# A change to a kernel

A Trainium2 kernel in raw Bass. Each change is traced through the code before it is run; then its result is given, and at the end why.

## The inputs

From the reference program:

~~~python
kernel_name = 'mk_macaron_d1_jaxref_r4_0318c1'
_drawn_inputs = setup_inputs
def setup_inputs(seed: int=0):
    np.random.seed(seed)
    _w = jnp.asarray
    def _L0_attn_setup():
        import jax, jax.numpy as jnp
        import numpy as np
        NUM_HEADS = 16
        ROPE_BASE = 10000.0
        QK_GAIN_INIT = 12.0
        EPS = 1e-06
        ROPE_MASK = jnp.asarray(np.tile([1.0, 0.0], NUM_HEADS // 2), dtype=jnp.float32)
        def _rope_cos_sin(seqlen, head_dim, dtype):
            half = head_dim // 2
            inv_freq = ROPE_BASE ** (-jnp.arange(0, half, dtype=jnp.float32) / half)
            theta = jnp.arange(seqlen, dtype=jnp.float32)[:, None] * inv_freq[None, :]
            return (jnp.cos(theta).astype(dtype), jnp.sin(theta).astype(dtype))
        def _apply_rope(t, cos, sin):
            d2 = t.shape[-1] // 2
            t1, t2 = (t[..., :d2], t[..., d2:])
            c = cos[None, :, None, :]
            s = sin[None, :, None, :]
            return jnp.concatenate([t1 * c - t2 * s, t1 * s + t2 * c], axis=-1)
        def _unit_norm(t):
            return t * jax.lax.rsqrt(jnp.sum(t * t, axis=-1, keepdims=True) + EPS)
        key = jax.random.key(seed)
        k0, k1, k2 = jax.random.split(key, 3)
        B, S, Dm = (2, 512, 512)
        x = jax.random.normal(k0, (B, S, Dm), dtype=jnp.float32)
        w_qkv = jax.random.normal(k1, (Dm, 3 * Dm), dtype=jnp.float32) * Dm ** (-0.5)
        w_out = jax.random.normal(k2, (Dm, Dm), dtype=jnp.float32) * Dm ** (-0.5)
        q_gain = jnp.full((NUM_HEADS,), QK_GAIN_INIT, dtype=jnp.float32)
        return {'x': x, 'w_qkv': w_qkv, 'w_out': w_out, 'q_gain': q_gain}
    _L0_attn_in = _L0_attn_setup()
    def _L0_ffn_setup():
        import jax, jax.numpy as jnp
        import numpy as np
        DIM_IN = 512
        DIM_HIDDEN = 2048
        key = jax.random.key(seed)
        k_x, k_g, k_u, k_d = jax.random.split(key, 4)
        s_in = 1.0 / np.sqrt(DIM_IN)
        s_hid = 1.0 / np.sqrt(DIM_HIDDEN)
        x = jax.random.normal(k_x, (4, 512, DIM_IN), dtype=jnp.float32)
        w_gate = jax.random.uniform(k_g, (DIM_HIDDEN, DIM_IN), jnp.float32, -s_in, s_in)
        w_up = jax.random.uniform(k_u, (DIM_HIDDEN, DIM_IN), jnp.float32, -s_in, s_in)
        w_down = jax.random.uniform(k_d, (DIM_IN, DIM_HIDDEN), jnp.float32, -s_hid, s_hid)
        return {'x': x, 'w_gate': w_gate, 'w_up': w_up, 'w_down': w_down}
    _L0_ffn_in = _L0_ffn_setup()
    _d = {'L0_attn_x': _L0_attn_in['x'], 'L0_attn_w_qkv': _L0_attn_in['w_qkv'], 'L0_attn_w_out': _L0_attn_in['w_out'], 'L0_attn_q_gain': _L0_attn_in['q_gain'], 'L0_ffn_w_gate': _L0_ffn_in['w_gate'], 'L0_ffn_w_up': _L0_ffn_in['w_up'], 'L0_ffn_w_down': _L0_ffn_in['w_down']}
    _x0 = _d['L0_attn_x']
    _d['L0_attn_x'] = jax.random.normal(jax.random.fold_in(jax.random.key(seed), 1), (8, 512, 512), dtype=_x0.dtype)
    del _x0
    return _d
def setup_inputs(seed=0):
    import zlib
    import numpy as np
    out = dict(_drawn_inputs(seed))
    spreads = {'L0_attn_q_gain': (12.0, 0.2)}
    factors = {}
    for name, (base, spread) in spreads.items():
        noise = np.random.default_rng([zlib.crc32(name.encode()), seed]).standard_normal(out[name].shape)
        drawn = base * np.exp(spread * noise) if base else spread * noise
        out[name] = jnp.asarray(drawn.astype(out[name].dtype))
    for name, factor in factors.items():
        out[name] = (out[name] * factor).astype(out[name].dtype)
    return out
~~~

## The kernel

This version passes the check below. Parts that the changes do not touch are left out, as marked.

~~~python
import concourse.bass as bass
from concourse import mybir
from concourse.alu_op_type import AluOpType as ALU
ACT = mybir.ActivationFunctionType
AX_X = mybir.AxisListType.X
RMAX = bass.bass_isa.ReduceOp.max
F32, F16, BF16, I32 = mybir.dt.float32, mybir.dt.float16, mybir.dt.bfloat16, mybir.dt.int32
P = 128
B, S, D, H = 8, 512, 512, 16
HD = D // H
HID = 2048
KC = D // P
TT = S // P
HC = HID // P
HH = H // 2
TH = S // 2
GH = 4
ST = 3 * HD
MR = 2 * GH
# ... lines 20 to 23 left out
LEAST = 2.0 ** -60
MASKED = -1e36
EXP_BITS = 0x7F800000
LN2 = 0.6931471805599453
def build(nc, x, w_qkv, w_out, q_gain, w_gate, w_up, w_down, rope, out):
    def sb(name, cols, dt):
        return nc.alloc_sbuf_tensor(name, [P, cols], dt)
    WG = sb("WG", 2 * KC * HID, F16)[:, :].rearrange("p (s k n) -> p s k n", s=2, k=KC)
    WU = sb("WU", 2 * KC * HID, F16)[:, :].rearrange("p (s k n) -> p s k n", s=2, k=KC)
    WD = sb("WD", 2 * HC * D, F16)[:, :].rearrange("p (s k n) -> p s k n", s=2, k=HC)
# ... lines 34 to 36 left out
    for name, words in (("xa", TT * D), ("xt", KC * S), ("ffn", 2 * TH + 2 * TH), ("xn", D), ("qt", HH * S // 2),
# ... lines 38 to 49 left out
    xa = words("xa").rearrange("p (t d) -> p t d", t=TT)
    xb = words("xb").rearrange("p (t d) -> p t d", t=TT)
    X = [xa, xb]
# ... lines 53 to 72 left out
    FAR = HC - 2
# ... lines 74 to 76 left out
    RAW = [arena[:, 2048 * (i + 1):2048 * (i + 2)].rearrange("p (i d) -> p i d", i=4) for i in range(4)]
    wide = WQ.rearrange("p s k n -> p (s k n)").bitcast(F32), WO.rearrange("p s k n -> p (s k n)").bitcast(F32)
    WD32 = [wide[q // 3][:, q % 3 * 4 * D:(q % 3 + 1) * 4 * D].rearrange("p (k n) -> p k n", n=D) for q in range(4)]
    assert at - KC * 3 * D >= place["work"][0] and place["kt"][0] + place["kt"][1] >= place["qt"][0] + D + FAR * TH
    RAWQ = arena[:, at - KC * 3 * D:at].rearrange("p (k n) -> p k n", k=KC)
    WDflat = WD.rearrange("p s k n -> p (s k n)").bitcast(F32)
    RAWD = [WDflat[:, HID * i:HID * (i + 1)] for i in range(4)]
    RAWO = words("xb")
    ident = sb("ident", P, F32)
    ident16 = sb("ident16", P, F16)
    identb = sb("identb", P, BF16)
    maskq = sb("maskq", P, BF16)
    ropet = sb("ropet", TT * 64, F32)
    ropev = ropet[:, :].rearrange("p (t c) -> p t c", t=TT)
    gain = sb("gain", 5 * H, F32)
# ... lines 92 to 98 stand in the diff
    qmax = sb("qmax", KC, F32)
    pick = sb("pick", GH, F32)
    dmax = sb("dmax", HC, F32)
    pgs = sb("pgs", HC, F32)
    gmax = sb("gmax", 3, F32)
    gall = sb("gall", 3, F32)
    gpow = sb("gpow", 3, F32)
    grec = sb("grec", 3, F32)
    gscale = sb("gscale", 3, F32)
    unscale = sb("unscale", 4, F32)
    stat = sb("stat", 6 * TT, F32)
    mv = sb("mv", 2 * TT, F32)
    var2 = sb("var2", TT, F32)
# ... lines 112 to 116 left out
    mneg = sb("mneg", TT * HH, F32)
    mst = sb("mst", TT * MR, F16)
    yrec = sb("yrec", GH * TT, F32)
    lnbias = sb("lnbias", 1, F32)
    psum = nc.alloc_psum_tensor("psum", [P, 8 * 512], F32)
    def ps(b, a=0, n=512):
        return psum[:, b * 512 + a:b * 512 + a + n]
    def ps16(b):
        return psum[:, b * 512:(b + 1) * 512].bitcast(F16)
    def wd_bank(m):
        return (0, 1, 2, 6, 7)[m % 5]
    QSEG = {3: 0, 2: 512, 0: 896, 1: 1024}
    KSEG = {0: 0, 1: 512, 3: 896, 2: 1024}
    QBANKS, KBANKS = ((3,), (2, 0), (1,)), ((0,), (1, 3), (2,))
    PCOLS = (slice(0, 512), slice(512, SW))
    OUT_BANK = (2, 0, 1, 2)
    names = """c_in raw0 raw1 raw2 raw3 down_in qkv_in out_in c_made wscaled wsent w_tr w_hi w_lo
        dn_tr dn_st gmax_in gmax_all scales wd_hi wd_lo sel_done pro_hi pro_lo dve_pro pool_pro
        x_in0 x_in1 stored0 stored1 x1_done x2_done out_ready var_ready rstd_ready xn_done xt_ps xt_hi xt_lo
        qk_ps v_ps qs_done sq_done vhi_done vlo_done ssq_ready r_ready qn_done rope_done
        st_hi st_lo qt_ps kt_ps qt_ev kt_ev s1_ps smax_done mst_done mt_ps mt_copied mrow_done
        s2_ps exp_done cut_done phi_done plo_done pv_ps y_read ynorm_done yt_ps yt_hi yt_lo op_ps
        gu_ps tanh_done a_done gated h_hi h_lo down_done dve_chain pool_chain"""
    s = {n: nc.alloc_semaphore(n) for n in names.split()}
    STEPS = 2 * HC
    PARK = nc.dram_tensor("park", (2, TH, D), F32, kind="Internal").ap()
    EARLY, LATER = (2, 0, 1), (B - 3, 1, 0)
    HALVES = [(0, 0, 0), (0, 0, 1), EARLY, (1, 0, 0), (1, 0, 1), (0, 1, 0), (0, 1, 1), (2, 0, 0)]
    for b in range(3, B):
        HALVES += [h for h in ((b - 2, 1, 0), (b - 2, 1, 1), (b, 0, 0), (b, 0, 1)) if h != LATER]
    HALVES += [(B - 2, 1, 0), (B - 2, 1, 1), LATER, (B - 1, 1, 0), (B - 1, 1, 1)]
    steps = [(b, f, HC * th + c) for b, f, th in HALVES for c in range(HC)]
    place_of_step = {step: j for j, step in enumerate(steps)}
# ... lines 150 to 152 left out
        p, th = slot(b, u, t // 2)
        return X[p][:, 2 * th + t % 2, :]
    def xt_of(b, u, t):
        p, th = slot(b, u, t // 2)
        return XT[p][:, :, :, th * TH + t % 2 * P:th * TH + (t % 2 + 1) * P]
    def ffn_units(j):
# ... lines 159 to 162 left out
        units = [gate, up, down] if i % HC == 0 else [down, gate, up]
        if HC < j <= n:
            units[0] = units[0] + [("gated", j - 1)]
            units[1] = units[1] + [("parts", j - 1)]
        if down and i % HC == HC - 1:
# ... lines 168 to 171 left out
    def order():
        o = []
        pieces = []
        for j in range(HC):
            pieces += [[("gate", j)] + [("gated", j - 1)] * (j > 0), [("up", j)] + [("parts", j - 1)] * (j > 0)]
        pieces += [[("down", 0), ("gated", HC - 1)], [("down", 1), ("parts", HC - 1)]] + [[("down", j)] for j in range(2, HC - 2)]
        pieces += [piece for j in range(HC, len(steps) + 2) for piece in ffn_units(j)]
# ... lines 179 to 185 left out
        def put(*stages):
            if goal["count"] is not None:
                return
            for stage in stages:
                seen[stage] = at[0]
                o.append(stage)
                held[0] = stage[0] == "values" or held[0] and stage[0] != "y out"
        def normalize(after, b, u, tiles):
            stage = {}
            for i, t in enumerate(tiles):
                for n, name in zip(PACE, ("stats", "norm", "turn", "split")):
                    stage.setdefault(3 * i + n, []).append((name, b, u, t))
            for n in range(max(stage) + 1):
                side.append((after, sorted(stage.get(n, []), key=lambda x: ("split", "turn", "norm", "stats").index(x[0]))))
        def next_side():
            _, stages = side.pop(0)
            put(*stages)
            turned[:] = [stage for stage in stages if stage[0] == "turn"]
        def beside():
            if side and at[0] >= side[0][0] and not (held[0] and "turn" in [name for name, *_ in side[0][1]]):
                next_side()
        def piece(light=True):
            if at[0] == len(pieces) or goal["count"] is not None:
                return
            for name, j in [stage for stage in pieces[at[0]] if stage[0] == "gate"]:
                b, f, i = steps[j]
                while i % HC == 0 and ("split", b, 2 * f, 2 * (i // HC) + 1) not in seen:
                    next_side()
            put(*pieces[at[0]])
            at[0] += 1
            if later and at[0] >= later[0][0]:
                put(later.pop(0)[1])
            for name, j in [stage for stage in pieces[at[0] - 1] if stage[0] == "residual"]:
                b, f, i = steps[j]
                th = i // HC
                tiles = (2 * th, 2 * th + 1)
                if (b, f, th) == EARLY:
                    put(("store", "x1", b, th))
                    later.append((at[0] + 3, ("load", "x", 1, 1)))
# ... lines 225 to 227 left out
                else:
                    put(("store", "out", b, th))
                    after = {(0, 1): (2, 1, 1), (B - 2, 0): (B - 3, 2, 0)}.get((b, th), (b + 2, 0, th))
                    if after[0] < B and (b, f, th) != LATER:
                        later.append((at[0] + 3, ("load", ("x", "x1", "x2")[after[1]], after[0], after[2])))
# ... lines 233 to 244 left out
        def bank3(*stages):
            while turned and goal["count"] is None:
                piece()
            put(*stages)
# ... lines 249 to 251 left out
        def projections(b, hf, w):
            for t in range(TT + 1):
                if t < TT:
                    until(("split", b, 1, t))
                    put(("qkv", b, hf, t))
                if t:
                    put(("unit", b, hf, t - 1))
                if t < TT:
                    put(("qk out", b, hf, t))
                fill(w["qk"] if t else w["qk first"])
                if t == 0 and hf:
                    bank3(("y turn", b, 0, 1))
                if t < TT:
                    put(("v out", b, hf, t))
                if t == TT:
                    fill(w["ends"])
                if t:
                    put(("stack", b, hf, t - 1))
                    fill(w["stack"])
                    bank3(("stack turn", b, hf, t - 1), ("stack out", b, hf, t - 1))
# ... lines 272 to 274 left out
        def maxima(b, hf, h, w):
            put(("scores max", b, hf, h))
            for bank in range(3):
                fill(w, False)
                put(("row max", b, hf, h, bank))
        def max_group(b, hf, g, w):
            put(("maxima", b, hf, g))
            fill(w["maxima"])
            bank3(("max rows", b, hf, g))
            fill(w["max rows"])
            put(("max rows copy", b, hf, g))
        def heads(b, hf, w):
# ... lines 287 to 289 left out
            for h in range(HH):
                put(("scores", b, hf, h), ("exp", b, hf, h, 0))
                fill(w["scores"])
                put(("exp", b, hf, h, 1))
# ... lines 294 to 296 left out
                put(("exp high", b, hf, h, 0))
                if h:
                    put(("y out", b, hf, h - 1))
                fill(w["high"])
                put(("exp high", b, hf, h, 1))
                if h:
                    put(("y norm", b, hf, h - 1))
                put(("exp low", b, hf, h, 0))
                fill(w["low"], False)
                put(("exp low", b, hf, h, 1))
                if h == GH:
                    bank3(("y turn", b, hf, 0))
# ... lines 309 to 314 left out
            if hf == 0:
                bank3(("values", b, hf, HH - 1))
                fill(w["end values"])
                put(("y out", b, hf, HH - 1), ("y norm", b, hf, HH - 1))
        def out(b, w):
            put(("out part", b, 0))
            bank3(("values", b, 1, HH - 1))
            fill(w["out 0"])
            put(("y out", b, 1, HH - 1), ("y norm", b, 1, HH - 1), ("out part", b, 1))
            fill(w["out 1"])
            bank3(("y turn", b, 1, 1))
            put(("out part", b, 2))
            fill(w["out 2"])
            for t in range(TT - 1):
                put(("out", b, t), ("out residual", b, t))
            fill(w["out 3"])
            if goal["count"] is None:
                normalize(at[0], b, 2, (0, 1) if b != B - 3 else (2, 3))
            put(("out part", b, TT - 1), ("out", b, TT - 1), ("out residual", b, TT - 1))
            if b == B - 3:
                put(("store", "x2", b, 0))
                if goal["count"] is None:
                    later.append((at[0] + 3, ("load", "x", B - 1, 0)))
        def attention(b):
            w = FEW if b in SHORT else MANY
            for hf in range(2):
                projections(b, hf, w)
                heads(b, hf, w)
# ... lines 343 to 359 stand in the diff
        late.update({37 + 2 * k: [("magnitude", 0, k)] for k in range(KC)})
        late.update({45: [("magnitude", 1, 0)], 47: [("scales", 0, 0)], 50: [("weights", 1, 0)]})
        late.update({53 + 2 * g: [("pickers", g)] for g in range(GH)})
        late.update({52 + 4 * k: [("weights", 0, k)] for k in range(KC)})
        while ("split", 0, 1, 1) not in seen or at[0] < first_piece[2, 0, HC] - 12:
            piece()
            put(*late.get(at[0], []))
            if at[0] == first_piece[0, 0, STEPS - 8]:
                normalize(at[0], 2, 0, (2, 3))
                normalize(at[0], 1, 0, (0, 1))
        for b in range(B):
            if b:
                if b - 1 != B - 3:
# ... lines 373 to 375 left out
            end = first_piece[b, 1, 0 if b != B - 3 else HC] - 3 * LEFT
# ... lines 377 to 388 left out
    MANY = {"qk": 1.88, "qk first": 1, "ends": 3, "stack": 2, "v first": 1.25, "turned": 1, "max first": 0.4,
            "maxima": 1, "max rows": 1, "scores": 1, "exp": 1.5, "high": 1, "low": 1, "max": 1,
            "head": 1, "end": 1, "end values": 1, "out 0": 1, "out 1": 2, "out 2": 1, "out 3": 1}
    FEW = {"qk": 1, "qk first": 2, "ends": 2.4, "stack": 2, "v first": 1, "turned": 1, "max first": 0.32,
           "maxima": 1, "max rows": 1, "scores": 0.8, "exp": 1.2, "high": 0.8, "low": 0.8, "max": 0.56,
           "head": 0.56, "end": 1, "end values": 1, "out 0": 1.25, "out 1": 1.25, "out 2": 1, "out 3": 1.5}
    ORDER = order()
    norms = [stage[1:] for stage in ORDER if stage[0] == "norm"]
    place_of_norm = {norm: k for k, norm in enumerate(norms)}
# ... lines 398 to 401 left out
    def head_no(b, hf, h):
        return b * H + hf * HH + h
# ... lines 404 to 412 left out
    def loaded(what):
        th = 0 if what in LOADS[0] else 1
        return f"x_in{th}", 16 * (LOADS[th].index(what) + 1)
    def stored(what):
        th = 0 if what in STORES[0] else 1
        return f"stored{th}", 16 * (STORES[th].index(what) + 1)
    def run(stages):
        for stage in ORDER:
            if stage[0] in stages:
                stages[stage[0]](*stage[1:])
    with nc.Block() as block:
        @block.sync
# ... lines 425 to 440 stand in the diff
            sp.wait_ge(s["w_tr"], 8)
            sp.dma_start(RAWO.rearrange("p (k n) -> p k n", k=KC), w_out.rearrange("(k p) n -> p k n", p=P)).then_inc(s["out_in"], 16)
            sp.wait_ge(s["pro_lo"], 1)
            sp.wait_ge(s["xn_done"], TT)
            sp.dma_start(xb[:, 0:2, :], half_of(x[1], 0)).then_inc(s["x_in0"], 16)
            sp.dma_start(xb[:, 2:4, :], half_of(x[2], 1)).then_inc(s["x_in1"], 16)
            def store(kind, b, th):
                what = kind, b, th
                if kind == "out":
                    name, k = half_done(b, 1, th)
                    sp.wait_ge(s[name], k)
                    (p, at), to = slot(b, 2, th), half_of(out[b], th)
                elif kind == "x1":
                    name, k = half_done(b, 0, th)
                    sp.wait_ge(s[name], k)
                    (p, at), to = slot(b, 0, th), PARK[0].rearrange("(t p) d -> p t d", p=P)
                else:
                    sp.wait_ge(s["x2_done"], TT * b + 2 * th + 2)
                    (p, at), to = (b % 2, th), PARK[1].rearrange("(t p) d -> p t d", p=P)
                sp.dma_start(to, X[p][:, 2 * at:2 * at + 2, :]).then_inc(s[stored(what)[0]], 16)
            def load(kind, b, th):
                what = kind, b, th
                if kind == "x1":
                    name, k = stored(what)
                    sp.wait_ge(s[name], k)
                    gone, at, of = ("out", 0, 1), (b % 2, th), PARK[0].rearrange("(t p) d -> p t d", p=P)
                elif kind == "x2":
                    name, k = stored(what)
                    sp.wait_ge(s[name], k)
                    gone, at, of = ("out", B - 2, 0), slot(b, 2, th), PARK[1].rearrange("(t p) d -> p t d", p=P)
                else:
                    gone = {(1, 1): ("x1", 2, 1), (B - 1, 0): ("x2", B - 3, 0)}.get((b, th), ("out", b - 2, th))
                    at, of = slot(b, 0, th), half_of(x[b], th)
                name, k = stored(gone)
                sp.wait_ge(s[name], k)
                p, half = at
                sp.dma_start(X[p][:, 2 * half:2 * half + 2, :], of).then_inc(s[loaded(what)[0]], 16)
            run({"store": store, "load": load})
            for th in range(2):
                sp.wait_ge(s[f"stored{th}"], 16 * len(STORES[th]))
        @block.gpsimd
        def _(pool):
            n = [0]
            def link(ins):
                n[0] += 1
                ins.then_inc(s["pool_pro"], 1)
                pool.wait_ge(s["pool_pro"], n[0])
            for m in (ident, ident16, identb, maskq):
                link(nc.gpsimd.memset(m[:, :], 0.0))
            link(nc.gpsimd.memset(mhalf[:, :], -0.5))
            rows = pick[ST:ST + MR, :]
            link(nc.gpsimd.memset(rows, 4096.0))
            link(nc.gpsimd.affine_select(out=rows, in_=rows, compare_op=ALU.is_ge, fill=0.0, base=0, pattern=[[-2, GH]], channel_multiplier=1))
            link(nc.gpsimd.affine_select(out=rows, in_=rows, compare_op=ALU.is_ge, fill=0.0, base=1, pattern=[[2, GH]], channel_multiplier=-1))
            link(nc.gpsimd.memset(mst[:, :], 0.0))
            link(nc.gpsimd.memset(halves("v"), 1.0))
            for m in (ident, ident16, identb):
                link(nc.gpsimd.affine_select(out=m[:, :], in_=m[:, :], compare_op=ALU.not_equal, fill=1.0,
                                             base=0, pattern=[[-1, P]], channel_multiplier=1))
            nc.gpsimd.affine_select(out=maskq[:, :], in_=maskq[:, :], compare_op=ALU.is_ge, fill=MASKED,
                                    base=0, pattern=[[-1, P]], channel_multiplier=1).then_inc(s["c_made"], 1)
# ... lines 502 to 504 left out
            def stats(b, u, t):
                pool.wait_ge(s["var_ready"], place_of_norm[b, u, t] + 1)
                nc.gpsimd.tensor_tensor(rstd[:, t:t + 1], var2[:, t:t + 1], mhalf[:, 0:1], ALU.pow).then_inc(s["rstd_ready"], 1)
            def qkv_out(b, hf, t):
                c = slice(16 * (t % 2), 16 * (t % 2) + 16)
                pool.wait_ge(s["ssq_ready"], tile_no(b, hf, t) + 1)
                nc.gpsimd.tensor_tensor(rn[:, c], ss2[:, c], mhalf[:, :], ALU.pow).then_inc(s["r_ready"], 1)
            def rotate(b, hf, t):
# ... lines 513 to 517 left out
                def table(a, w):
                    return ropev[:, t, a:a + w].unsqueeze(1).broadcast_to([P, HH, w])
                nc.gpsimd.tensor_tensor(U, ev, table(0, HD), ALU.mult)
                nc.gpsimd.tensor_tensor(W[:, :, 0:hw], ev[:, :, hw:HD], table(HD, hw), ALU.mult)
                turns[0] += 1
                nc.gpsimd.tensor_tensor(W[:, :, hw:HD], ev[:, :, 0:hw], table(HD + hw, hw), ALU.mult).then_inc(s["pool_chain"], 1)
# ... lines 524 to 530 left out
                pool.wait_ge(s["exp_done"], 2 * k + m + 1)
                if m:
                    zero(P32[:, KSEG[1]:KSEG[1] + P].unsqueeze(1), 1)
                    zero(P32[:, KSEG[3]:KSEG[3] + 2 * P].rearrange("p (a n) -> p a n", a=2), 2).then_inc(s["cut_done"], 1)
                else:
                    zero(P32[:, 0:P].unsqueeze(1), 1).then_inc(s["cut_done"], 1)
            def wd_scales(*_):
                pool.wait_ge(s["gmax_in"], 1)
                nc.gpsimd.partition_all_reduce(gall[:, 0:1], gmax[:, 0:1], P, RMAX).then_inc(s["gmax_all"], 1)
            def scales(*_):
                pool.wait_ge(s["gmax_in"], 3)
                nc.gpsimd.partition_all_reduce(gall[:, 1:3], gmax[:, 1:3], P, RMAX).then_inc(s["gmax_all"], 1)
            run({"stats": stats, "qk out": qkv_out, "unit": rotate, "exp": exp, "wd scales": wd_scales, "scales": scales})
# ... lines 544 to 551 stand in the diff
            def w_out(j):
                act.wait_ge(s["w_tr"], j + 1)
                W = WG if j < 4 else WU
                for k in range(KC):
                    nc.scalar.activation(W[:, 0, k, (j % 4) * 512:(j % 4 + 1) * 512], ps((j % 2) * 4 + k), ACT.Copy).then_inc(s["w_hi"], 1)
            def wait(name, k):
                act.wait_ge(s[name], k)
            def wd_out(m):
                act.wait_ge(s["dn_tr"], m + 1)
                q, t = m // 4, m % 4
                nc.scalar.activation(WD32[q][:, :, t * P:(t + 1) * P], ps(wd_bank(m)).rearrange("p (k n) -> p k n", n=P), ACT.Copy).then_inc(s["dn_st"], 1)
            def wd_parts(k):
                act.wait_ge(s["scales"], 1)
# ... lines 565 to 570 left out
            def split(b, u, t):
                act.wait_ge(s["xt_ps"], place_of_norm[b, u, t] + 1)
                th = t // 2
                if (b, u, th) == (1, 0, 1):
                    act.wait_ge(s["gu_ps"], place_of_step[2, 0, 2 * HC - 1] + 1)
                elif (b, u, th) == (2, 1, 1):
                    act.wait_ge(s["gu_ps"], place_of_step[0, 1, 2 * HC - 1] + 1)
                elif (b, u, th) == (B - 1, 0, 0):
                    act.wait_ge(s["op_ps"], TT * (B - 2))
                elif (b, u, th) == (B - 3, 2, 0):
                    act.wait_ge(s["gu_ps"], place_of_step[B - 2, 1, HC - 1] + 1)
                elif u == 0 and b > 1 and (b, th) != (2, 1):
                    act.wait_ge(s["gu_ps"], place_of_step[b - 2, 1, HC * (th + 1) - 1] + 1)
# ... lines 584 to 613 left out
            def exp(b, hf, h, m):
# ... lines 615 to 618 left out
                nc.scalar.activation(P32[:, c], ps(0, 0, SW)[:, c], ACT.Exp, bias=lnbias[:, 0:1], scale=hscale[:, c1:c1 + 1]).then_inc(s["exp_done"], 1)
# ... lines 620 to 628 left out
            def gated(j):
                c = steps[j][2] % HC
# ... lines 631 to 633 left out
                nc.scalar.activation(fH[j % 2], ps(4 + j % 2, 0, TH), ACT.Tanh, scale=tscale[:, c:c + 1]).then_inc(s["tanh_done"], 1)
            def parts(j):
                act.wait_ge(s["gated"], j + 1)
                if j >= HC:
                    act.wait_ge(s["down_done"], j - 1)
                nc.scalar.activation(H2(j)[0], fH[j % 2], ACT.Copy).then_inc(s["h_hi"], 1)
            def weights(out_, k):
                if out_:
                    act.wait_ge(s["scales"], 2)
# ... lines 643 to 645 left out
                    nc.scalar.activation(WQ[:, 0, k], RAWQ[:, k], ACT.Copy, scale=gscale[:, 1:2]).then_inc(s["pro_hi"], 1)
            run({"pickers": pickers, "w rows": scale_rows, "w out": w_out, "wd out": wd_out, "wd parts": wd_parts, "split": split, "qk out": qk_out, "v out": v_out, "stack": stack, "stack out": stack_out, "max rows": max_rows,
                 "weights": weights, "exp": exp, "exp high": exp_high, "y turn": y_turn, "gated": gated, "parts": parts})
        @block.vector
        def _(dve):
            V_ = nc.vector
            n = [0]
            def link(ins):
                n[0] += 1
                ins.then_inc(s["dve_pro"], 1)
                dve.wait_ge(s["dve_pro"], n[0])
            def power_of_two(out, in_):
# ... lines 658 to 686 stand in the diff
                dve.wait_ge(s[name], k)
            def chained(ins):
                links[0] += 1
                ins.then_inc(s["dve_chain"], 1)
                dve.wait_ge(s["dve_chain"], links[0])
            def stats(b, u, t):
                th = t // 2
                if (b, u, th) in ((2, 1, 1), (B - 3, 2, 0)):
                    wait(*loaded((f"x{u}", b, th)))
                elif u == 2:
                    dve.wait_ge(s["x2_done"], TT * b + t + 1)
                elif u == 1:
                    dve.wait_ge(s["x1_done"], half_done(b, 0, th)[1] - 1 + t % 2)
                else:
                    wait(*loaded(("x", b, th)))
                chained(V_.bn_stats(stat[:, 6 * t:6 * t + 6], x_of(b, u, t)))
                chained(V_.bn_aggr(mv[:, 2 * t:2 * t + 2], stat[:, 6 * t:6 * t + 6]))
                V_.tensor_scalar(var2[:, t:t + 1], mv[:, 2 * t + 1:2 * t + 2], LN_EPS, 2.0 ** -18, ALU.add, ALU.mult).then_inc(s["var_ready"], 1)
            xn_reader = [None, None]
# ... lines 706 to 711 stand in the diff
                V_.tensor_scalar(xn[i], x_of(b, u, t), mv[:, 2 * t:2 * t + 1], rstd[:, t:t + 1], ALU.subtract, ALU.mult).then_inc(s["xn_done"], 1)
            def split(b, u, t):
                dve.wait_ge(s["xt_hi"], place_of_norm[b, u, t] + 1)
                xt = xt_of(b, u, t)
                V_.tensor_tensor(xt[:, 1], ps(3).rearrange("p (k n) -> p k n", k=KC), xt[:, 0], ALU.subtract).then_inc(s["xt_lo"], 1)
            def gated(j):
                g, u = ps(4 + j % 2, 0, TH), ps(4 + j % 2, TH, TH)
                dve.wait_ge(s["tanh_done"], j + 1)
                V_.scalar_tensor_tensor(out=fH[j % 2], in0=fH[j % 2], scalar=1.0, in1=g, op0=ALU.add, op1=ALU.mult).then_inc(s["a_done"], 1)
                dve.wait_ge(s["a_done"], j + 1)
                V_.scalar_tensor_tensor(out=fH[j % 2], in0=fH[j % 2], scalar=2.0 ** -50, in1=u, op0=ALU.mult, op1=ALU.mult).then_inc(s["gated"], 1)
            def parts(j):
                dve.wait_ge(s["h_hi"], j + 1)
                V_.tensor_tensor(H2(j)[1], fH[j % 2], H2(j)[0], ALU.subtract).then_inc(s["h_lo"], 1)
            def residual(j):
                b, f, i = steps[j]
                dve.wait_ge(s["down_done"], j + 1)
                name, _ = half_done(b, f, i // HC)
                for t in (2 * (i // HC), 2 * (i // HC) + 1):
                    V_.scalar_tensor_tensor(out=x_of(b, 2 * f, t), in0=ps(6 + t % 2), scalar=unscale[:, 0:1], in1=x_of(b, 2 * f, t),
                                            op0=ALU.mult, op1=ALU.add).then_inc(s[name], 1)
            def qk_out(b, hf, t):
                c = slice(16 * (t % 2), 16 * (t % 2) + 16)
                dve.wait_ge(s["sq_done"], tile_no(b, hf, t) + 1)
                chained(V_.tensor_reduce(ss[:, c], qn[t % 2].rearrange("p (h c) -> p h c", c=HD), AX_X, ALU.add))
                V_.tensor_scalar(ss2[:, c], ss[:, c], QK_EPS, 2.0 ** -24, ALU.add, ALU.mult).then_inc(s["ssq_ready"], 1)
            def v_out(b, hf, t):
                dve.wait_ge(s["vhi_done"], tile_no(b, hf, t) + 1)
                V_.scalar_tensor_tensor(out=V[:, t, :, 0:HD], in0=ps(1, 0, 256).rearrange("p (h c) -> p h c", c=HD), scalar=2.0 ** -17,
                                        in1=V[:, t, :, HD:2 * HD], op0=ALU.mult, op1=ALU.subtract).then_inc(s["vlo_done"], 1)
            def unit(b, hf, t):
# ... lines 743 to 745 left out
                chained(V_.tensor_tensor(rn[:, 16 * b2:16 * b2 + HH], rn[:, 16 * b2:16 * b2 + HH], gain[:, 4 * H + hf * HH:4 * H + (hf + 1) * HH], ALU.mult))
                V_.tensor_tensor(qn[b2].rearrange("p (h c) -> p h c", c=HD), qs[b2].rearrange("p (h c) -> p h c", c=HD),
                                 rn[:, 16 * b2:16 * b2 + 16].unsqueeze(2).broadcast_to([P, 2 * HH, HD]), ALU.mult).then_inc(s["qn_done"], 1)
# ... lines 749 to 758 left out
            def row_max(b, hf, h, bank):
                dve.wait_ge(s["s1_ps"], 3 * head_no(b, hf, h) + bank + 1)
                for t in QBANKS[bank]:
                    ins = V_.tensor_reduce(mnegv[:, t, h:h + 1], ps(0, QSEG[t], (t + 1) * P), AX_X, ALU.max, negate=True)
                ins.then_inc(s["smax_done"], 1)
            def maxima(b, hf, g):
# ... lines 765 to 769 left out
                chained(V_.tensor_scalar(mstv[:, :, :, 0], src, 2.0 ** -12, None, ALU.mult))
                V_.scalar_tensor_tensor(out=mstv[:, :, :, 1], in0=src, scalar=2.0 ** -12, in1=mstv[:, :, :, 0], op0=ALU.mult, op1=ALU.subtract).then_inc(s["mst_done"], 1)
            def max_rows(b, hf, g):
                dve.wait_ge(s["mt_copied"], group_no(b, hf, g) + 1)
                V_.tensor_copy(QT[ST:ST + MR, g * GH + 1:(g + 1) * GH, :],
                               QT[ST:ST + MR, g * GH, :].unsqueeze(1).broadcast_to([MR, GH - 1, S])).then_inc(s["mrow_done"], 1)
# ... lines 776 to 781 left out
            def y_out(b, hf, h):
# ... lines 783 to 789 left out
                V_.reciprocal(yrec[:, h % GH * TT:(h % GH + 1) * TT], yp[:, :, 2 * HD]).then_inc(s["dve_chain"], 1)
                chained(V_.tensor_copy(yv, yp[:, :, 0:HD]))
                V_.tensor_tensor(yv, yp[:, :, HD:2 * HD], yv, ALU.add).then_inc(s["y_read"], 1)
            def y_norm(b, hf, h):
                dve.wait_ge(s["y_read"], head_no(b, hf, h) + 1)
                yv, rec = Yf[:, :, h % GH, :], yrec[:, h % GH * TT:(h % GH + 1) * TT]
                V_.tensor_tensor(yv, yv, rec.unsqueeze(2).broadcast_to([P, TT, HD]), ALU.mult).then_inc(s["ynorm_done"], 1)
# ... lines 797 to 799 left out
            def out_residual(b, t):
                dve.wait_ge(s["op_ps"], TT * b + t + 1)
                x_t = X[b % 2][:, t, :]
                V_.scalar_tensor_tensor(out=x_t, in0=ps(OUT_BANK[t]), scalar=unscale[:, 2:3], in1=x_t, op0=ALU.mult, op1=ALU.add).then_inc(s["x2_done"], 1)
            def wd_max(q):
                dve.wait_ge(s["dn_st"], 4 * q + 4)
                pro_link(V_.tensor_reduce(dmax[:, 4 * q:4 * q + 4], WD32[q], AX_X, ALU.max, apply_absolute_value=True))
                if q == 3:
                    pro_link(V_.tensor_tensor(pgs[:, :], dmax[:, :], pgu[:, :], ALU.mult))
                    V_.tensor_reduce(gmax[:, 0:1], pgs[:, :], AX_X, ALU.max).then_inc(s["gmax_in"], 1)
            def wd_scales(*_):
                dve.wait_ge(s["gmax_all"], 1)
                power_of_two(gpow[:, 0:1], gall[:, 0:1])
                pro_link(V_.reciprocal(grec[:, 0:1], gpow[:, 0:1]))
                pro_link(V_.tensor_scalar(unscale[:, 0:1], gpow[:, 0:1], 2.0 ** -14, None, ALU.mult))
                pro_link(V_.tensor_scalar(gscale[:, 0:1], grec[:, 0:1], 2.0 ** 13, None, ALU.mult))
                V_.tensor_scalar(pgs[:, :], pgu[:, :], gscale[:, 0:1], None, ALU.mult).then_inc(s["scales"], 1)
                dve.wait_ge(s["scales"], 1)
            def wd_parts(k):
                dve.wait_ge(s["wd_hi"], k + 1)
                V_.scalar_tensor_tensor(out=WD[:, 1, k, :], in0=WD32[k // 4][:, k % 4, :], scalar=pgs[:, k:k + 1], in1=WD[:, 0, k, :], op0=ALU.mult, op1=ALU.subtract).then_inc(s["wd_lo"], 1)
            def magnitude(out_, k):
                wait("out_in" if out_ else "qkv_in", 16)
                if out_:
                    pro_link(V_.tensor_reduce(gmax[:, 2:3], RAWO, AX_X, ALU.max, apply_absolute_value=True))
                else:
                    pro_link(V_.tensor_reduce(qmax[:, k:k + 1], RAWQ[:, k], AX_X, ALU.max, apply_absolute_value=True))
            def scales(*_):
                V_.tensor_reduce(gmax[:, 1:2], qmax[:, :], AX_X, ALU.max).then_inc(s["gmax_in"], 2)
                dve.wait_ge(s["gmax_all"], 2)
                power_of_two(gpow[:, 1:3], gall[:, 1:3])
                pro_link(V_.reciprocal(grec[:, 1:3], gpow[:, 1:3]))
                pro_link(V_.tensor_scalar(unscale[:, 1:2], gpow[:, 1:2], 2.0 ** -22, None, ALU.mult))
                pro_link(V_.scalar_tensor_tensor(out=unscale[:, 2:3], in0=gpow[:, 1:2], scalar=2.0 ** -18, in1=gpow[:, 2:3], op0=ALU.mult, op1=ALU.mult))
                V_.tensor_scalar(gscale[:, 1:3], grec[:, 1:3], 2.0 ** 13, None, ALU.mult).then_inc(s["scales"], 1)
                dve.wait_ge(s["scales"], 2)
            def weights(out_, k):
                dve.wait_ge(s["pro_hi"], 1 if out_ else k + 2)
# ... lines 838 to 844 stand in the diff
        @block.tensor
        def _(pe):
            T_ = nc.tensor
            def three(o, lhs, rhs, first, last):
                T_.matmul(o, lhs(0), rhs(0), start=first, stop=False)
                T_.matmul(o, lhs(0), rhs(1), start=False, stop=False)
                return T_.matmul(o, lhs(1), rhs(0), start=False, stop=last)
# ... lines 852 to 858 stand in the diff
                    wait(*reader[bank])
                reader[bank] = last
            def turn(b, u, t):
                k, bank = place_of_norm[b, u, t], 3
                pe.wait_ge(s["xn_done"], k + 1)
                take(bank, "xt_lo", k + 1)
                for kc in range(KC):
                    ins = T_.transpose(ps(bank, kc * P, P), xn[xn_of(b, u, t)][:, kc * P:(kc + 1) * P], ident[:, :])
                ins.then_inc(s["xt_ps"], 1)
            def w_turn(j):
                pe.wait_ge(s["wscaled"], j + 1)
# ... lines 870 to 875 stand in the diff
            def wd_turn(m):
                q, t = m // 4, m % 4
                if m == 0:
                    pe.wait_ge(s["down_in"], 64)
                    pe.wait_ge(s["w_lo"], 32)
                if m >= 5:
                    pe.wait_ge(s["dn_st"], m - 4)
                for i in range(4):
                    ins = T_.transpose(ps(wd_bank(m), i * P, P), RAWD[t][:, (4 * q + i) * P:(4 * q + i + 1) * P], ident[:, :])
                ins.then_inc(s["dn_tr"], 1)
            def half_product(j, W, at):
                b, f, i = steps[j]
                c = i % HC
                p, th = slot(b, 2 * f, i // HC)
                for kc in range(KC):
                    ins = three(ps(4 + j % 2, at, TH), lambda q: W[:, q, kc, c * P:(c + 1) * P],
                                lambda q: XT[p][:, q, kc, th * TH:(th + 1) * TH], kc == 0, kc == KC - 1)
                return ins
            def gate(j):
# ... lines 895 to 900 stand in the diff
            def up(j):
                half_product(j, WU, TH).then_inc(s["gu_ps"], 1)
            def down(j):
                c = steps[j][2] % HC
                pe.wait_ge(s["h_lo"], j + 1)
                if j < HC:
                    pe.wait_ge(s["wd_lo"], j + 1)
                if j and c == 0:
                    b, f, i = steps[j - 1]
                    wait(*half_done(b, f, i // HC))
                for t in range(2):
                    ins = three(ps(6 + t), lambda q: H2(j)[q][:, t * P:(t + 1) * P], lambda q: WD[:, q, c, :], c == 0, c == HC - 1)
                ins.then_inc(s["down_done"], 1)
            def qkv(b, hf, t):
# ... lines 915 to 920 left out
                elif hf:
                    pe.wait_ge(s["phi_done"], 2 * head_no(b, 1, 0))
                    reader[2] = None
# ... lines 924 to 938 left out
            def stack_turn(b, hf, t):
                i = tile_no(b, hf, t)
                pe.wait_ge(s["st_lo"], i + 1)
                take(2, "qt_ev", i + 1)
# ... lines 943 to 945 left out
                take(3, "kt_ev", i + 1)
# ... lines 947 to 966 left out
            def max_rows(b, hf, g):
                k = group_no(b, hf, g)
                pe.wait_ge(s["mst_done"], k + 1)
                take(3, "mt_copied", k + 1)
# ... lines 971 to 987 left out
            def values(b, hf, h):
                k = head_no(b, hf, h)
                pe.wait_ge(s["plo_done"], 2 * (k + 1))
                take(3, "y_read", k + 1)
# ... lines 992 to 997 left out
            def y_turn(b, hf, g):
                k = group_no(b, hf, g)
                pe.wait_ge(s["ynorm_done"], GH * (k + 1))
                take(3, "yt_lo", k + 1)
# ... lines 1002 to 1015 left out
            def out_product(b, t):
                pe.wait_ge(s["yt_lo"], group_no(b + 1, 0, 0))
                out_chunks(b, t, [KC - 1]).then_inc(s["op_ps"], 1)
                if t == 3:
                    reader[2] = "x2_done", TT * b + 4
            run({"w turn": w_turn, "wd turn": wd_turn, "turn": turn, "gate": gate, "up": up, "down": down, "qkv": qkv, "stack turn": stack_turn, "scores max": scores_max,
                 "max rows": max_rows, "scores": scores, "values": values, "y turn": y_turn,
# ... lines 1023 to 1031 left out
def kernel(**inputs):
# ... lines 1033 to 1037 left out
    for name in _INS:
        a = np.ascontiguousarray(inputs[name])
        arrays[f"in_{name}"] = a
        args.append(nc.dram_tensor(f"in_{name}", a.shape, F32, kind="ExternalInput").ap())
    arrays["rope_table"] = rope_table()
    args.append(nc.dram_tensor("rope_table", (S, 64), F32, kind="ExternalInput").ap())
    args.append(nc.dram_tensor("out", (B, S, D), F32, kind="ExternalOutput").ap())
# ... lines 1045 to 1047 left out
~~~

## The check

Each version is built for the chip and then run in the instruction-level simulator with its race detector on. The run must end, and the outputs must be finite and agree with the reference within bounds. A version can fail by a data race, a semaphore race, a deadlock, NaN or inf, wrong values, a read of memory that it has not written, or a refusal by the build. The simulator fills memory that was never written with NaN and refuses most reads of bytes that still belong to an earlier tile.

## Change 1, to the kernel above

~~~diff
--- before.py
+++ after.py
@@ -92,7 +92,6 @@
     hscale = sb("hscale", H, F32)
     wmax = sb("wmax", 32, F32)
     wpow = sb("wpow", 32, F32)
-    wrec = sb("wrec", 32, F32)
     wscale = sb("wscale", 32, F32)
     tscale = sb("tscale", HC, F32)
     pgu = sb("pgu", HC, F32)
@@ -343,17 +342,23 @@
             out(b, w)
         put(("w scales", 0), ("w rows", 0), ("w scales", 1))
         for j in range(8):
+            if j == 6:
+                put(("split", 0, 0, 0))
             if j + 2 < 8:
                 put(("w scales", j + 2))
             if j + 1 < 8:
                 put(("w rows", j + 1))
             put(("w turn", j))
+            if j == 4:
+                put(("stats", 0, 0, 0), ("stats", 0, 0, 1))
+            if j == 5:
+                put(("norm", 0, 0, 0), ("turn", 0, 0, 0), ("norm", 0, 0, 1))
             if j == 7:
-                put(("stats", 0, 0, 0), ("stats", 0, 0, 1), ("norm", 0, 0, 0), ("turn", 0, 0, 0), ("norm", 0, 0, 1))
+                put(("turn", 0, 0, 1), ("split", 0, 0, 1))
             put(("w out", j))
-        put(("split", 0, 0, 0), ("turn", 0, 0, 1), ("split", 0, 0, 1))
         normalize(24, 0, 0, (2, 3))
         late = {n + 1: [("wd turn", n), ("wd out", n)] + [("wd max", n // 4)] * (n % 4 == 3) for n in range(HC)}
+        late[3].append(("gains",))
         late[19] = [("wd scales", 0)]
         for k in range(HC):
             late[20 + k] = [("wd parts", k)]
@@ -425,16 +430,20 @@
         def _(sp):
             def half_of(batch, th):
                 return batch[th * TH:(th + 1) * TH, :].rearrange("(t p) d -> p t d", p=P)
-            sp.dma_start(ropev, rope.rearrange("(t p) c -> p t c", p=P)).then_inc(s["c_in"], 16)
-            sp.dma_start(gain[:, 0:H], q_gain.rearrange("(a n) -> a n", a=1).broadcast_to([P, H])).then_inc(s["c_in"], 16)
             for j in range(8):
-                w = (w_gate if j < 4 else w_up)[(j % 4) * 512:(j % 4 + 1) * 512, :]
+                w = (w_gate if j < 4 else w_up)[(j % 4) * 512:(j % 4 + 1) * 512, :].rearrange("(i p) d -> p i d", p=P)
                 if j >= 4:
                     sp.wait_ge(s["w_tr"], j - 3)
-                sp.dma_start(RAW[j % 4], w.rearrange("(i p) d -> p i d", p=P)).then_inc(s[f"raw{j % 4}"], 16)
-                if j in (4, 5):
-                    th = j - 4
-                    sp.dma_start(xa[:, 2 * th:2 * th + 2, :], half_of(x[0], th)).then_inc(s[f"x_in{th}"], 16)
+                if j == 0:
+                    for i in (0, 2):
+                        sp.dma_start(RAW[0][:, i:i + 2, :], w[:, i:i + 2, :]).then_inc(s["raw0"], 16)
+                else:
+                    sp.dma_start(RAW[j % 4], w).then_inc(s[f"raw{j % 4}"], 16)
+                if j == 3:
+                    for th in range(2):
+                        sp.dma_start(xa[:, 2 * th:2 * th + 2, :], half_of(x[0], th)).then_inc(s[f"x_in{th}"], 16)
+                    sp.dma_start(ropev, rope.rearrange("(t p) c -> p t c", p=P)).then_inc(s["c_in"], 16)
+                    sp.dma_start(gain[:, 0:H], q_gain.rearrange("(a n) -> a n", a=1).broadcast_to([P, H])).then_inc(s["c_in"], 16)
             for t in range(4):
                 sp.dma_start(RAWD[t], w_down[t * P:(t + 1) * P, :]).then_inc(s["down_in"], 16)
             sp.dma_start(RAWQ, w_qkv.rearrange("(k p) n -> p k n", p=P)).then_inc(s["qkv_in"], 16)
@@ -544,8 +553,10 @@
         @block.scalar
         def _(act):
             def scale_rows(j):
-                act.wait_ge(s["wsent"], j + 1)
+                act.wait_ge(s["wsent"], j + 2 if j else 1)
                 for i in range(4):
+                    if j == 0 and i == 2:
+                        act.wait_ge(s["wsent"], 2)
                     c, r = 4 * j + i, RAW[j % 4][:, i, :]
                     ins = nc.scalar.activation(r, r, ACT.Copy, scale=wscale[:, c:c + 1])
                 ins.then_inc(s["wscaled"], 1)
@@ -658,29 +669,35 @@
                 link(V_.tensor_scalar(out, in_, LEAST, None, ALU.max))
                 link(V_.tensor_scalar(out.bitcast(I32), out.bitcast(I32), EXP_BITS, None, ALU.bitwise_and))
             link(V_.memset(lnbias[:, :], 14 * LN2))
-            dve.wait_ge(s["c_in"], 32)
-            g0, g1, g2, g3, g4 = (gain[:, i * H:(i + 1) * H] for i in range(5))
-            link(V_.tensor_scalar(g1.bitcast(I32), g0.bitcast(I32), 0x7FFFFFFF, None, ALU.bitwise_and))
-            power_of_two(g2, g1)
-            link(V_.reciprocal(g3, g2))
-            link(V_.tensor_tensor(g4, g0, g3, ALU.mult))
-            link(V_.tensor_scalar(hscale[:, :], g2, 2.0 ** -24, None, ALU.mult))
             def w_scales(j):
-                c = slice(4 * j, 4 * j + 4)
-                dve.wait_ge(s[f"raw{j % 4}"], 16 * (j // 4 + 1))
-                link(V_.tensor_reduce(wmax[:, c], RAW[j % 4], AX_X, ALU.max, apply_absolute_value=True))
-                power_of_two(wpow[:, c], wmax[:, c])
-                link(V_.reciprocal(wrec[:, c], wpow[:, c]))
-                V_.tensor_scalar(wscale[:, c], wrec[:, c], 2.0 ** 13, None, ALU.mult).then_inc(s["wsent"], 1)
+                for i in range(0, 4, 2 if j == 0 else 4):
+                    if j:
+                        c, rows = slice(4 * j, 4 * j + 4), RAW[j % 4]
+                        dve.wait_ge(s[f"raw{j % 4}"], 48 if j == 4 else 16 * (j // 4 + 1))
+                    else:
+                        c, rows = slice(i, i + 2), RAW[0][:, i:i + 2, :]
+                        dve.wait_ge(s["raw0"], 8 * i + 16)
+                    link(V_.tensor_reduce(wmax[:, c], rows, AX_X, ALU.max, apply_absolute_value=True))
+                    link(V_.tensor_scalar(wpow[:, c], wmax[:, c], LEAST, 2.0 ** -13, ALU.max, ALU.mult))
+                    link(V_.tensor_scalar(wpow[:, c].bitcast(I32), wpow[:, c].bitcast(I32), EXP_BITS, None, ALU.bitwise_and))
+                    V_.reciprocal(wscale[:, c], wpow[:, c]).then_inc(s["wsent"], 1)
+                if j == 7:
+                    link(V_.tensor_scalar(tscale[:, :], wpow[:, 0:HC], 2.0 ** -10, None, ALU.mult))
+                    link(V_.scalar_tensor_tensor(out=pgu[:, :], in0=wpow[:, 0:HC], scalar=2.0 ** 31, in1=wpow[:, HC:2 * HC], op0=ALU.mult, op1=ALU.mult))
             def w_out(j):
                 W = WG if j < 4 else WU
                 for k in range(KC):
                     dve.wait_ge(s["w_hi"], 4 * j + k + 1)
                     c = slice((j % 4) * 512, (j % 4 + 1) * 512)
                     V_.tensor_tensor(W[:, 1, k, c], ps((j % 2) * 4 + k), W[:, 0, k, c], ALU.subtract).then_inc(s["w_lo"], 1)
-                if j == 7:
-                    link(V_.tensor_scalar(tscale[:, :], wpow[:, 0:HC], 2.0 ** -23, None, ALU.mult))
-                    link(V_.scalar_tensor_tensor(out=pgu[:, :], in0=wpow[:, 0:HC], scalar=2.0 ** 5, in1=wpow[:, HC:2 * HC], op0=ALU.mult, op1=ALU.mult))
+            def gains(*_):
+                dve.wait_ge(s["c_in"], 32)
+                g0, g1, g2, g3, g4 = (gain[:, i * H:(i + 1) * H] for i in range(5))
+                link(V_.tensor_scalar(g1.bitcast(I32), g0.bitcast(I32), 0x7FFFFFFF, None, ALU.bitwise_and))
+                power_of_two(g2, g1)
+                link(V_.reciprocal(g3, g2))
+                link(V_.tensor_tensor(g4, g0, g3, ALU.mult))
+                link(V_.tensor_scalar(hscale[:, :], g2, 2.0 ** -24, None, ALU.mult))
             pro_link = link
             links = [0]
             def wait(name, k):
@@ -706,6 +723,8 @@
             def norm(b, u, t):
                 k, i = place_of_norm[b, u, t], xn_of(b, u, t)
                 dve.wait_ge(s["rstd_ready"], k + 1)
+                if (b, u, t) == (0, 0, 0):
+                    dve.wait_ge(s["w_tr"], 6)
                 if xn_reader[i]:
                     wait(*xn_reader[i])
                 xn_reader[i] = "xt_ps", k + 1
@@ -838,7 +857,7 @@
                 W, raw, c = ((WO, RAWO, 2) if out_ else (WQ[:, :, k:k + 1], RAWQ[:, k], 1))
                 V_.scalar_tensor_tensor(out=W[:, 1].rearrange("p k n -> p (k n)"), in0=raw, scalar=gscale[:, c:c + 1],
                                         in1=W[:, 0].rearrange("p k n -> p (k n)"), op0=ALU.mult, op1=ALU.subtract).then_inc(s["pro_lo"], 1)
-            run({"w scales": w_scales, "w out": w_out, "wd max": wd_max, "wd scales": wd_scales, "wd parts": wd_parts, "magnitude": magnitude, "scales": scales, "weights": weights,
+            run({"gains": gains, "w scales": w_scales, "w out": w_out, "wd max": wd_max, "wd scales": wd_scales, "wd parts": wd_parts, "magnitude": magnitude, "scales": scales, "weights": weights,
                  "stats": stats, "norm": norm, "split": split, "gated": gated, "parts": parts, "residual": residual,
                  "qk out": qk_out, "v out": v_out, "unit": unit, "stack": stack, "stack out": stack_out, "row max": row_max,
                  "maxima": maxima, "max rows copy": max_rows, "exp low": exp_low, "y norm": y_norm, "y out": y_out, "y turn": y_turn, "out residual": out_residual})
@@ -852,7 +871,7 @@
             pe.wait_ge(s["c_made"], 1)
             def wait(name, k):
                 pe.wait_ge(s[name], k)
-            reader = {2: None, 3: ("w_lo", 28)}
+            reader = {2: None, 3: ("w_lo", 20)}
             scored = [None]
             def take(bank, *last):
                 if reader[bank]:
@@ -870,6 +889,8 @@
                 if j >= 2:
                     pe.wait_ge(s["w_lo"], 4 * (j - 1))
                 for k in range(KC):
+                    if j == 6 and k == 3:
+                        take(3, "w_lo", 28)
                     for i in range(4):
                         ins = T_.transpose(ps((j % 2) * 4 + k, i * P, P), RAW[j % 4][:, i, k * P:(k + 1) * P], ident[:, :])
                 ins.then_inc(s["w_tr"], 1)
@@ -895,6 +916,8 @@
                 b, f, i = steps[j]
                 if j >= 2:
                     pe.wait_ge(s["gated"], j - 1)
+                if j in (0, 1, 12):
+                    pe.wait_ge(s["w_lo"], 29 + j if j < 2 else 32)
                 if i % HC == 0:
                     pe.wait_ge(s["xt_lo"], place_of_norm[b, 2 * f, 2 * (i // HC) + 1] + 1)
                 half_product(j, WG, 0)
~~~

### Trace

1. The hunks in order:
   - `wrec` is dropped.
   - `order()` moves the first stats/norm/turn/split into w-turn rounds 4..7 and adds `("gains",)` to `late[3]`.
   - The sync queue loads RAW[0] in two halves, with x, rope and gain after j=3.
   - `scale_rows` waits on `wsent` counts 1, 2 and j+2.
   - The DVE gain block becomes a stage. `w_scales` writes wpow/wscale by a new formula, and tscale/pgu move to j==7.
   - `norm` gains a `w_tr` 6 wait.
   - The PE `reader[3]` becomes ("w_lo", 20), `w_turn` takes bank 3 at j=6 k=3, and `gate` gains `w_lo` waits.

2. raw0 counts. RAW[0] receives two DMAs, for 32, and later j=4 for 48. The waits are `8 * i + 16`: i=0 gives 16, i=2 gives 32. Could 16 be met by a mixture of both DMAs? Both are issued back to back with no wait between them, on the one semaphore `raw0`. The Trainium skill's DMA page says each participating engine posts its own +1, and that two DMAs in flight sharing a semaphore let a wait of 16 pass before the first has landed. The first wait guards rows 0:2 only. With 8 increments from each DMA, the count is 16 while half the first DMA is missing. So a wait of 16 here can be satisfied by different increments, unless the simulator treats a DMA's increment as one step.

3. Whether the older code used one semaphore in the same pattern bears on this. `c_in` had two DMAs and only the total 32 awaited; `down_in` has four and 64 is awaited. `raw1` had 16 then 32, but the second is issued after `sp.wait_ge(s["w_tr"], j - 3)`, so the first had landed. `x_in0`: xa at 16, then x[1] at 32 issued after `xn_done` TT, again ordered. Stores: `stored(what)` waits 16*(index+1), and stores on one `stored{th}` are separated by waits on computation, though two could be in flight in principle: ("x1",2,1) then ("out",0,1). Each of those is issued after `half_done`, much later in time but not by a wait on the former store's completion. The former's load waits: `load("x",1,1)` waits for x1's store before a later store of th 1 is issued, on the same queue. So each prior pattern orders its partial waits. Only the new raw0 pair issues a second increment with an intermediate wait and no order between.

4. The j=4 load on raw0 reaches 48 and waits on `w_tr` 1, which follows both halves through `wscaled`, `wsent` 2 and raw0 32. That one is ordered.

5. wsent. w_scales(0) posts 2, each later j one more: after j the total is j+2. `scale_rows(j)` waits j+2, and for j=0 waits 1 then 2. These are single-engine DVE increments, in order. Activations i=0,1 read wscale columns 0,1 after wsent 1, which covers c=0:2. Rows 2,3 follow wsent 2. Closed.

6. The scale formula. Before: power_of_two(max(w, LEAST)), reciprocal, times 2^13. After: max, times 2^-13, mask to exponent, reciprocal; wpow' = wpow·2^-13, so wscale = 2^13/wpow, the same. tscale used wpow·2^-23; now wpow'·2^-10, the same. pgu used 2^5·wg·wu; now 2^31·wpow'², which is 2^31·2^-26 = 2^5. Equal. The final reciprocal reads wpow after `link`, so it is ordered. The second link at j==7 reads wpow, which is complete; no link depends on wscale.

7. tscale/pgu writers. They are now linked inside w_scales(7), before w_out(7) in DVE order. Act's `gated` readers come after w_lo/`gu_ps`, whose dependency chain runs through `wsent` 9: the increment precedes the tscale write. Does anything order `gated(0)`'s read of tscale after it? `tanh` waits are in left-out lines, but gate(0) waits `w_lo` 29. w_lo is posted by DVE instructions issued after the link's own `dve.wait_ge(s["dve_pro"], n[0])`, so the chain holds.

8. gains in `late[3]`: readers of hscale and g4 are attention stages, far later in the order. `unit` on DVE is behind the links; Act's `exp` reads hscale after `s1_ps` chains through `unit`. c_in 32 is awaited before the read, total form. Closed. Pool's `rotate` reads ropev: it needs c_in, and `qn_done` from `unit` comes after gains' wait of 32 on DVE, so it is transitively ordered.

9. x loads. `xa` lies in the arena; RAW[i] covers arena words 2048..10240 and xa is the first name placed, TT*D = 2048 words, so 0..2048 if placed first. Loads now go out at j=3 with no wait; xa has no earlier writer in the prologue. stats(0,0,t) waits `loaded(("x",0,0))`, 16. Closed on the printed placement.

10. xn and XT against RAW. `norm` (0,0,0) now waits `w_tr` 6, so turns 0..5 are done reading RAW[0] and RAW[1]; RAW[2], RAW[3] remain live for j=6,7. Order of names is xa, xt, ffn, xn: xt is KC*S = 2048 words (2048..4096, RAW[0]), ffn is 1024 (4096..5120), and xn's D words, 5120..5632 or more, sit in RAW[1] at 4096..6144. RAW[1]'s last use is j=5, and w_tr 6 covers it. RAW[0]'s last use is j=4. split(0,0,·) writes XT after turn, after norm, so after w_tr 6. Closed on printed sizes. Would sp reload RAW[1]? j=5 is its last load.

11. PE bank 3. w_turn(j) uses banks (j%2)*4+k. j=4 uses banks 0..3, evacuated by w_lo 20. turn(0,0,0) sits in round 5, take(3) waits w_lo 20. Then reader[3] is ("xt_lo",1); w_turn(6) at k=3 takes bank 3, waiting xt_lo 1, then sets w_lo 28. split(0,0,0) is put at the start of round 6, before `("w turn", 6)`, so xt_lo 1 is posted. Round 7's turn(0,0,1) waits w_lo 28, that is, w_out(6) complete, put in round 6. DVE round 5 order: norm, norm, then w_out(5). norm waits `w_tr` 6, posted by w_turn(5) put earlier in the same round, which waits w_lo 16 from round 3. No cycle. norm(0,0,1) before w_out(5) needs rstd from Pool's `stats` in round 4. Fine.

12. Act in round 6: split(0,0,0) waits xt_ps 1, which needs w_lo 20 from round 4. Fine.

13. gate. gate(0) uses bank 4 and waits w_lo 29 (w_out(7) k=0 is bank 4); gate(1) uses bank 5 and waits 30. gate(12) reads WG columns; the value 32 is reached before. up(0) reads WU columns 0:128, written by w_out(4). WU columns from 1536 (j=7) are first read at c=12, hence the 32. WG is complete at 16. Down's banks 6,7 follow `wd_turn`: m==0 waits w_lo 32 and uses bank 0; m=3 uses 6. Closed.

14. Return to step 2. The DMA increments the semaphore by 16 as spread steps, so a wait of 16 with 32 potentially in flight is satisfiable by mixed increments; the first half's reduction is then unordered with its own data. A detector that tracks which increments a wait depends on reports this at the first w_scales(0) wait, the earliest point in the program. Both DMAs are on the one sync queue, and the Trainium skill states completion there is not FIFO.

15. Forecast: the other changed places close; the raw0 wait of 16 does not. It is met first, at the first DVE weight wait, as a wait that increments from different DMAs can satisfy.

Verdict before the run: it fails with a semaphore race (chance of passing: 12 in 100).

### Result

The version failed with a semaphore race.

~~~text
SemaphoreRace: DVE (I-7420) waits for semaphore $101 raw0 >= 16, which can be met by SP (I-52) (incremented it to 16) and also by SP (I-53) (incremented it to 32): on hardware the wait may pass after either.
~~~

## Trying a fix

Step 2 found it: SP's I-52 and I-53 are the two halves of RAW[0], raising `raw0` to 16 and 32, and DVE's I-7420 waits for 16. The second half needs its own semaphore, which keeps both loads in flight; `raw0` then reaches 32 at j=4.

~~~diff
--- before.py
+++ after.py
@@ -130,5 +130,5 @@
     PCOLS = (slice(0, 512), slice(512, SW))
     OUT_BANK = (2, 0, 1, 2)
-    names = """c_in raw0 raw1 raw2 raw3 down_in qkv_in out_in c_made wscaled wsent w_tr w_hi w_lo
+    names = """c_in raw0 raw1 raw2 raw3 raw4 down_in qkv_in out_in c_made wscaled wsent w_tr w_hi w_lo
         dn_tr dn_st gmax_in gmax_all scales wd_hi wd_lo sel_done pro_hi pro_lo dve_pro pool_pro
         x_in0 x_in1 stored0 stored1 x1_done x2_done out_ready var_ready rstd_ready xn_done xt_ps xt_hi xt_lo
@@ -437,5 +437,5 @@
                 if j == 0:
                     for i in (0, 2):
-                        sp.dma_start(RAW[0][:, i:i + 2, :], w[:, i:i + 2, :]).then_inc(s["raw0"], 16)
+                        sp.dma_start(RAW[0][:, i:i + 2, :], w[:, i:i + 2, :]).then_inc(s[f"raw{2 * i}"], 16)
                 else:
                     sp.dma_start(RAW[j % 4], w).then_inc(s[f"raw{j % 4}"], 16)
@@ -674,8 +674,8 @@
                     if j:
                         c, rows = slice(4 * j, 4 * j + 4), RAW[j % 4]
-                        dve.wait_ge(s[f"raw{j % 4}"], 48 if j == 4 else 16 * (j // 4 + 1))
+                        dve.wait_ge(s[f"raw{j % 4}"], 16 * (j // 4 + 1))
                     else:
                         c, rows = slice(i, i + 2), RAW[0][:, i:i + 2, :]
-                        dve.wait_ge(s["raw0"], 8 * i + 16)
+                        dve.wait_ge(s[f"raw{2 * i}"], 16)
                     link(V_.tensor_reduce(wmax[:, c], rows, AX_X, ALU.max, apply_absolute_value=True))
                     link(V_.tensor_scalar(wpow[:, c], wmax[:, c], LEAST, 2.0 ** -13, ALU.max, ALU.mult))
~~~

Half i=0 raises only `raw0` and half i=2 only `raw4`, so each wait for 16 has one source. The j=4 load raises `raw0` to 32 after `w_tr` 1, which follows both first waits. One more semaphore is allocated, likely well inside the 256. The remaining risk is a second fault in the moved stages, such as the left-out placement of `xn` over RAW. Chance of passing: 87 in 100.

The patched version passed the check.

The run confirms that with `raw4` for the second half no race is reported and the outputs agree; the patched version was not run on a chip. The patch cures the fault: each half's wait for 16 counts one DMA, and no wait is added between the halves. It gives up no overlap and no part of the change, only one more semaphore. The forecast's doubt about `xn` over RAW rested on left-out lines, and the run raised nothing there.

## Why change 1 failed

Among DMA increments that the waiting engine does not yet know of, a wait below the full total is sound only if every uncounted one is ordered after the wait, or after the increments that it counted. The second half's increment was ordered after neither. Before the change one DMA stood on `raw0` for the wait for 16, and the next, for j=4, was issued only after `w_tr` 1, which followed that wait.

A chip could be harmed too (not run). The Trainium skill's DMA page reports a wait passing on a later DMA's early increments while earlier data is stale. The maximum and the row scaling of rows 0:2 could then use bytes not yet landed.

The trace in hindsight. Steps 2 and 14 decided it, and they hold. Step 2 left open whether an increment taken as one step would hide the fault. The message counts whole steps and still objects, because either DMA may finish first. Steps 7, 8, 9 and 10 rested partly on left-out lines: the waits of `gated`, `exp` and `rotate`, and the arena placement. The patched version keeps those changes, and the simulator raised nothing there. Step 13's `w_lo` counts hold: 29 and 30 are k=0 and k=1 of `w_out(7)`.

To carry over. When one load is split into several DMAs so that a consumer can start on the first part, check, for every wait below the full total, that each increment it does not count is ordered after the wait, or after the increments that it counts.
